# A change to a kernel

A Trainium2 kernel in raw Bass. Each change is traced through the code before it is run; then its result is given, and at the end why.

## The inputs

From the reference program:

~~~python
kernel_name = 'mk_gnn_resnorm_d2_gnn_r8_ce1a88'
~~~

The reference program's inputs, by name, type and shape:

~~~text
x: float32 [6250, 256]
src: int32 [206250]
dst: int32 [206250]
edge_attr_128: float32 [206250, 128]
edge_attr_64: float32 [206250, 64]
L0_gnn_W_message: float32 [320, 256]
L0_gnn_mlp_W0: float32 [256, 256]
L0_gnn_mlp_b0: float32 [256]
L0_gnn_mlp_W1: float32 [256, 256]
L0_gnn_mlp_b1: float32 [256]
L0_gnn_mlp_W2: float32 [256, 256]
L0_gnn_mlp_b2: float32 [256]
L0_gnn_ln_aggr_scale: float32 [256]
L0_gnn_ln_aggr_bias: float32 [256]
L0_gnn_ln_out_scale: float32 [256]
L0_gnn_ln_out_bias: float32 [256]
L1_gnn_w_W: float32 [256, 256]
L1_gnn_w_b: float32 [256]
L1_gnn_ew_W: float32 [128, 256]
L1_gnn_ew_b: float32 [256]
L1_gnn_a_W: float32 [768, 1]
L1_gnn_a_b: float32 [1]
~~~

## The kernel

This version passes the check below. Parts that the changes do not touch are left out, as marked.

~~~python
from contextlib import ExitStack
import concourse.bass as bass
from concourse import mybir
ALU = mybir.AluOpType
ACT = mybir.ActivationFunctionType
F32 = mybir.dt.float32
BF16 = mybir.dt.bfloat16
I32 = mybir.dt.int32
U32 = mybir.dt.uint32
U16 = mybir.dt.uint16
AX = mybir.AxisListType
P = 128
GC = 7
TURN = 4
L = 16
U = 2
TILES = L * U
EB = 4
SUMS = (5, 5, 5, 4, 4, 4, 4, 4)
HR = 4
SA = sum(SUMS)
NB_SUMS = len(SUMS)
# ... lines 23 to 37 left out
def build(nc, a, n_nodes, n_edges):
    z = sizes(n_nodes, n_edges)
    NT, NB, GP, RT, EP, NPM, NCH = (z[n] for n in ("tiles", "blocks", "gp", "rec_tiles", "passes", "most_passes", "chunks"))
    USED, NTA = z["used"], z["sum_tiles"]
    NH = NB + 1
    D = a["x"].shape[1]
    DE0 = a["edge64"].shape[2]
    W0 = D + DE0
    KC = D // P
    HW = D + 2
    NS = NT // L
    NGC = RT // GC
# ... lines 50 to 54 left out
    NBP = NB + NB % 2
# ... lines 56 to 60 left out
    with ExitStack() as top:
        def sb(name, shape, dt=F32, ctx=top):
            return ctx.enter_context(nc.sbuf_tensor(name, shape, dt))
        def sem(name, ctx=top):
# ... lines 65 to 73 left out
        pairs = [top.enter_context(nc.psum_tensor(f"bank{i}", [P, 1024], F32)) for i in range(4)]
        banks = [pairs[i // 2][:, i % 2 * 512:(i % 2 + 1) * 512] for i in range(8)]
        opened = sem("opened")
        def wait_alone(eng, *waits):
            waits = [(on, eng.to_reg(count)) for on, count in waits]
            eng.wait_ge(opened, 1)
            for on, count in waits:
                eng.wait_ge(on, count)
# ... lines 82 to 89 left out
        lane = sb("lane", [P, 1])
        ident = sb("ident", [P, P])
        ones = sb("ones", [P, P])
# ... lines 93 to 104 left out
        ones_bf = sb("ones_bf", [P, P], BF16)
# ... lines 106 to 109 left out
        mid = top.enter_context(ExitStack())
        hi_f = sb("hi_f", [P, NT], BF16, mid)
        key = sb("key", [P, 3, NT], BF16, mid)
        r_all = sb("r_all", [P, NT + TILES], F32, mid)
# ... lines 114 to 120 stand in the diff
            clear_after(ctx)
            dst_i = sb("dst_i", [P, NT], I32, ctx)
            hi_i = sb("hi_i", [P, NT], I32, ctx)
            low_i = sb("low_i", [P, NT], I32, ctx)
# ... lines 125 to 170 left out
            block_f = sb("block_f", [P, NPM + 1], F32, ctx)
# ... lines 172 to 187 left out
            PACK = 512 // NB
# ... lines 189 to 191 left out
            def _(sp):
                sp.dma_start(dst_g[:], a["dst_groups"]).then_inc(idx_in, 16)
                sp.dma_start(dst_i[:], a["dst"]).then_inc(idx_in, 16)
                sp.dma_start(hi_i[:], a["src"]).then_inc(idx_in, 16)
                sp.dma_start(src_i[:], a["src"][:, 0:NTA]).then_inc(idx_in, 16)
                sp.wait_ge(blank_ready, 1)
                for n in range(2):
                    sp.dma_start(recs[n * SPAN:(n + 1) * SPAN, :].rearrange("(p t) w -> p (t w)", p=P), blank[:]).then_inc(blanked, 16)
                sp.wait_ge(blanked, 2 * 16)
            @block.gpsimd
            def _(pool):
# ... lines 203 to 205 left out
                nc.gpsimd.iota(gnum_ci[:], pattern=[[1, max(NGC, NPM)]], base=0, channel_multiplier=0).then_inc(iota_done, 1)
# ... lines 207 to 210 left out
            def _(pe):
# ... lines 212 to 217 left out
                for g in range(NS):
                    pe.wait_ge(here_ready, g + 1)
                    bank, at = banks[g // PACK % 2], g % PACK * NB
# ... lines 221 to 226 left out
                nc.tensor.matmul(banks[2][:, 0:NGC], ones[0:NB, :], past[0:NB, :], start=True, stop=True).then_inc(sums_ready, 1)
            @block.scalar
            def _(act):
                for j in range(-(-NS // PACK)):
                    n = min(PACK, NS - j * PACK)
                    act.wait_ge(counted, j * PACK + n)
                    nc.scalar.copy(cnt_bc[:, j * PACK:j * PACK + n, :].rearrange("p g b -> p (g b)"),
                                   banks[j % 2][:, 0:n * NB]).then_inc(kept, 1)
            @block.vector
            def _(dve):
                done = [0]
                def link(ins):
                    done[0] += 1
                    ins.then_inc(dve_done, 1)
                    dve.wait_ge(dve_done, done[0])
# ... lines 242 to 320 left out
                link(v.tensor_scalar(done_p, gnum_c[:, 0:NPM], end_col[:, 0:1], None, ALU.is_ge))
                link(v.tensor_scalar(jumps_p, done_p, jump_col[:, 0:1], None, ALU.mult))
                v.memset(zrow[:], 0.0).then_inc(passed_ready, 1)
                link(v.memset(block_f[:, 0:1], float(NB)))
                link(v.tensor_scalar(edges_i, gnum_c[64:65, 0:NPM], float(EP + 1), None, ALU.min))
                for j, (n, c, many) in enumerate(PIECES):
                    dve.wait_ge(tables_ready, j + 1)
# ... lines 328 to 334 stand in the diff
                link(v.tensor_tensor(base_go[:, :, 1], block_f[:, 1:NPM + 1], block_f[:, 0:NPM], ALU.is_equal))
                link(v.tensor_scalar(base_go[:, :, 0], block_f[:, 1:NPM + 1], float(P), None, ALU.mult))
                for g in range(NS):
                    if g >= 2:
                        dve.wait_ge(counted, g - 1)
                    v.tensor_tensor(in_pairs(here[g % 2][:]), pairs_over(iota_b[:], L),
                                    over_pairs(hi_two[:, g * L:(g + 1) * L, :], NBP), ALU.is_equal).then_inc(here_ready, 1)
# ... lines 342 to 380 left out
                link(v.tensor_scalar(redo[:], over[:], float(NS - 1), 1.0, ALU.mult, ALU.add))
                dve.wait_ge(sums_ready, 1)
                link(v.tensor_scalar(end_col[:], cum[:, NB - 1:NB], float(TURN - 1), None, ALU.add))
                link(v.tensor_copy(turns_i[:], end_col[:]))
                link(v.tensor_scalar(turns_i[:], turns_i[:], TURN.bit_length() - 1, None, ALU.logical_shift_right))
                link(v.tensor_scalar(c_turns[:, 0:1], turns_i[:], 2, None, ALU.max))
                link(v.tensor_scalar(c_turns[:, 1:2], c_turns[:, 0:1], 1, None, ALU.subtract))
# ... lines 388 to 401 stand in the diff
            hot = [sb(f"hot{u}", [P, max(SUMS), P], F32, ctx) for u in range(HR)]
            picked = [sb(f"picked{j}", [P, max(SUMS)], I32, ctx) for j in range(NB_SUMS)]
            rel = sb("rel", [P, SA], F32, ctx)
            base_cur = sb("base_cur", [P, 1], F32, ctx)
            go = sb("go", [P, 1], F32, ctx)
            feats = sb("feats", [P, 2 * EB * P], F32, ctx)
            unused = sb("unused", [P, EB, D + 2], BF16, ctx)
# ... lines 409 to 415 left out
            hb = sb("hb", [P, TILES, NBP], BF16, ctx)
# ... lines 417 to 433 left out
            rstd = sb("rstd", [P, 1], F32, ctx)
            std = sb("std", [P, 1], F32, ctx)
            spare = sb("spare", [P, 1], F32, ctx)
            eps = [sb(f"eps{n}", [P, 1], F32, ctx) for n in range(3)]
            h_t = sb("h_t", [P, KC, P], F32, ctx)
            x1_cur = u_n
            x1_t = h_t
            tab = sb("tab", [P, HW], F32, ctx)
            p_cur = sb("p_cur", [P, 1], F32, ctx)
            w_in = sem("w_in", ctx)
            consts = sem("consts", ctx)
            dve_done = sem("dve_done2", ctx)
            f_in = [sem(f"f_in{k}", ctx) for k in range(2)]
            x_in = [sem(f"x_in{j}", ctx) for j in range(NB_SUMS)]
            e_in = [sem(f"e_in{j}", ctx) for j in range(NB_SUMS)]
# ... lines 449 to 458 stand in the diff
            SORT, TURNED, S_PS = banks[4][:, 0:3 * N2], banks[4][0:N2, 3 * N2:3 * N2 + P], banks[5][:, 0:W0]
            assert 3 * N2 + P <= 512
            Y0, LOG0, SUM0 = 2 * EB, EB, NB_SUMS
            STARTS = [sum(SUMS[:j]) for j in range(NB_SUMS)]
            BATCH = [j for j, n in enumerate(SUMS) for _ in range(n)]
            FIRST, LAST = 3, 30
            SUM_AT = [FIRST + s * (LAST - FIRST + 1) // SA for s in range(SA)]
# ... lines 466 to 471 stand in the diff
            def edges_at(eng, p):
                return eng.value_load(edges_i[:, bass.ds(p, 1)], min_val=0, max_val=EP + 1)
            @block.sync
            def _(sp):
                def load(dst, src):
                    sp.dma_start(dst, src).then_inc(w_in, 16)
                load(w_edge[:, 0:D], a["ew_W"])
                for n, name in enumerate(("a_tgt", "a_nbr", "a_edge")):
                    load(row[name], a["a_W"][n:n + 1, :].to_broadcast([P, D]))
                for name in ("w_b", "ew_b", "aggr_scale", "aggr_bias", "out_scale", "out_bias"):
                    load(row[name], a[name].to_broadcast([P, D]))
                load(ab_col[:], a["a_b"].to_broadcast([P, 1]))
                for c in range(KC):
                    load(w_msg[:, c, :], a["W_message"][c * P:(c + 1) * P, :])
                    load(w_node[:, c, :], a["w_W"][c * P:(c + 1) * P, :])
                    for n in range(3):
                        load(w_mlp[:, n, c, :], a[f"mlp_W{n}"][c * P:(c + 1) * P, :])
# ... lines 489 to 495 stand in the diff
                    sp.dma_start(x_blk[:], a["x"][bass.ds(d * P, P), :]).then_inc(nx["x"], 16)
                n = count_of(sp)
                with sp.Fori(0, n) as p:
                    load_x(p)
                    e = edges_at(sp, p)
                    t0 = tile_at(sp, p)
                    for c in range(TILES // EB):
                        sp.wait_ge(o["y_ready"], p * TILES + (c * EB - EB + Y0))
                        sp.dma_start(feats[:, c % 2 * EB * P:(c % 2 + 1) * EB * P],
                                     a["edge128"][:, bass.ds(e * (TILES * P) + c * EB * P, EB * P)]).then_inc(f_in[c % 2], 16)
                        j, at = c, STARTS[c]
# ... lines 507 to 513 stand in the diff
                p_ = nc.gpsimd
                def write(p, u):
                    wait_alone(pool, (o["rows_ready"], p * U + (u + 1)), (o["at_ready"], p * U + (u + 1)), (rows_out, p * (U * 16) + u * 16))
                    pool.indirect_dma_start(out=recs, out_offset=bass.IndirectOffsetOnAxis(ap=at_now[u][0:N2, :].bitcast(U32), axis=0),
                                            in_=out_rows[u][0:N2, :], in_offset=None).then_inc(rows_out, 16)
                def gathers(p, *batches):
                    for j in batches:
                        wait_alone(pool, (o["picked_ready"], p * NB_SUMS + (j + 1)), (o["summed"], p * NB_SUMS + (j + 1)))
                        for s in range(SUMS[j]):
                            pool.indirect_dma_start(
# ... lines 524 to 529 stand in the diff
                with pool.Fori(0, n) as p:
                    gathers(p, 0)
                    write(p, 0)
                    gathers(p, 1, 2)
                    write(p, 1)
                    gathers(p, 3, 4, 5, 6, 7)
                for m in range(2):
                    for u in range(U):
                        write(n + m, u)
                pool.wait_ge(rows_out, n * (U * 16) + 2 * U * 16)
# ... lines 540 to 557 stand in the diff
                            continue
                        j = BATCH[s]
                        if s == 0:
                            pe.wait_ge(nx["s"], p + 1)
# ... lines 562 to 566 left out
                        ins = mm(S_PS, hot[j % HR][:, s - STARTS[j], :], rows[:, s, :], start=(s == 0), stop=(s == SA - 1),
                                 skip_group_check=True)
                        if s == STARTS[j] + SUMS[j] - 1:
                            ins.then_inc(o["summed"], 1)
                def triangle(p):
                    pe.wait_ge(o["tot_ready"], p + 1)
                    pe.wait_ge(o["tri_kept"], p)
# ... lines 574 to 577 left out
                def sort(w, u, tiles):
# ... lines 579 to 583 left out
                    for t in tiles:
                        at = u * L + t
# ... lines 586 to 589 left out
                def turn_rows(w, u):
                    pe.wait_ge(o["packed"], w * U + (u + 1))
                    for n in range(3):
                        ins = mm(TURNED, sorted_bf[:, n, :], ident_bf[:], start=(n == 0), stop=(n == 2), skip_group_check=True)
                    ins.then_inc(o["turned"], 1)
                def turn_s(d):
                    pe.wait_ge(nx["s"], d + 1)
                    for c in range(KC):
                        nc.tensor.transpose(TR[:, c * P:(c + 1) * P], s_cur[:, c * P:(c + 1) * P], ident[:])
# ... lines 599 to 604 stand in the diff
                       stop=True).then_inc(nx["agg"], 1)
                def turn(out, src, done):
                    for c in range(KC):
                        ins = nc.tensor.transpose(out[:, c * P:(c + 1) * P], src(c), ident[:])
                    ins.then_inc(nx[done], 1)
                def layer(n, before):
                    def fn(d):
                        pe.wait_ge(nx[before], d + 1)
                        for m in range(KC):
                            out = YT[:, m * P:(m + 1) * P]
                            for c in range(KC):
                                mm(out, w_mlp[:, n, c, m * P:(m + 1) * P], h_t[:, c, :], start=(c == 0), stop=False)
                            ins = mm(out, ident[:], h_t[:, m, :], start=False, stop=True)
                        ins.then_inc(nx[f"y{n}"], 1)
                    return fn
                def turn_h0(d):
                    pe.wait_ge(nx["h0"], d + 1)
# ... lines 622 to 632 stand in the diff
                def hidden(d):
                    pe.wait_ge(nx["x1t"], d + 1)
                    for c in range(KC):
                        ins = mm(ND[:, 0:D], x1_t[:, c, :], w_node[:, c, :], start=(c == 0), stop=(c == KC - 1))
                    ins.then_inc(nx["hid"], 1)
                node = {3: turn_s, 6: messages, 12: turn_h0, 15: layer(0, "h0t"), 18: layer(1, "res0"), 21: back, 28: turn_x1, 31: hidden}
                def body(p):
                    for kk in range(TILES):
                        edge(p, kk)
                        add_rows(p, kk)
                        for u, first in enumerate((4, 13)):
                            if first <= kk < first + 4:
                                sort(p, u, tuple(range((kk - first) * 4, (kk - first) * 4 + 4)))
                        if kk in (10, 19):
                            turn_rows(p, (10, 19).index(kk))
                        if kk in node:
# ... lines 649 to 657 stand in the diff
                for u in range(U):
                    sort(n, u, tuple(range(L)))
                    turn_rows(n, u)
                for kk in sorted(node):
                    node[kk](n)
# ... lines 663 to 674 stand in the diff
                    for u in range(U):
                        ins = s.copy(hb[:, u * L:(u + 1) * L, 0:NB], hf[:, u::U, 1:L + 1].rearrange("p b t -> p t b"))
                    ins.then_inc(o["hb_ready"], 1)
                def keep_triangle(p):
                    act.wait_ge(o["tri_ready"], p + 1)
                    for u in range(U):
                        ins = s.copy(hf[:, u::U, 0], TRI[:, u * NB:(u + 1) * NB])
                    ins.then_inc(o["tri_kept"], 1)
                def pack(w, u):
                    act.wait_ge(o["sorted"], w * U + (u + 1))
                    s.copy(sorted_bf[:].rearrange("p n c -> p (n c)"), SORT).then_inc(o["packed"], 1)
                def keep_rows(w, u):
                    act.wait_ge(o["turned"], w * U + (u + 1))
                    act.wait_ge(rows_out, w * (U * 16) + (u + 1) * 16)
                    s.copy(out_rows[u][0:N2, :], TURNED).then_inc(o["rows_ready"], 1)
                def take_s(d):
                    act.wait_ge(nx["sps"], d + 1)
                    s.copy(s_t[:, 0:KC * P], TR[:, 0:KC * P])
                    s.copy(s_t[0:DE0, KC * P:(KC + 1) * P], TR[0:DE0, KC * P:(KC + 1) * P]).then_inc(nx["st"], 1)
                def take_h0(d):
                    act.wait_ge(nx["h0ps"], d + 1)
                    s.copy(h_t[:].rearrange("p c n -> p (c n)"), TR[:, 0:KC * P]).then_inc(nx["h0t"], 1)
                def take_x1(d):
                    act.wait_ge(nx["x1ps"], d + 1)
                    s.copy(x1_t[:].rearrange("p c n -> p (c n)"), YT).then_inc(nx["x1t"], 1)
# ... lines 700 to 706 stand in the diff
                def deviation(*norms):
                    def fn(d):
                        for n in norms:
# ... lines 710 to 732 stand in the diff
                    body(p)
# ... lines 734 to 742 stand in the diff
                done = [0]
                def link(ins):
                    done[0] += 1
# ... lines 746 to 752 stand in the diff
                link(v.memset(keep[:], 1.0))
# ... lines 754 to 762 stand in the diff
                dve.wait_ge(w_in, W_LOADS * 16)
                link(v.tensor_tensor_reduce(junk, w_edge[:, 0:D], row["a_edge"], 1.0, 0.0, ALU.mult, ALU.add,
                                            w_edge[:, D:D + 1]))
# ... lines 766 to 768 left out
                link(v.tensor_copy(b_edge[:, 0:D], row["ew_b"]))
                link(v.tensor_tensor_reduce(junk, row["ew_b"], row["a_edge"], 1.0, 0.0, ALU.mult, ALU.add,
                                            b_edge[:, D:D + 1]))
                link(v.tensor_scalar(w_edge[:, D:D + 1], w_edge[:, D:D + 1], SLOPE, None, ALU.mult))
# ... lines 773 to 778 stand in the diff
                    v.tensor_tensor(hf[:, :, 1:L + 1].rearrange("p (b u) t -> p b u t", u=U),
                                    hi_f[:, bass.ds(at, TILES)].rearrange("p (u t) -> p u t", u=U).unsqueeze(1).to_broadcast([P, NB, U, L]),
                                    iota_bt[:].rearrange("p b (u t) -> p b u t", u=U), ALU.is_equal).then_inc(o["hf_ready"], 1)
                def totals(p, n):
# ... lines 783 to 786 left out
                    else:
                        wait_alone(dve, (o["folded"], p * 2 + n))
                        low, high = fold[:, :, 0:wide], fold[:, :, wide:2 * wide]
                    v.tensor_tensor(fold[:, :, 0:wide], low, high, ALU.add).then_inc(o["folded" if n < 2 else "tot_ready"], 1)
                SCANS = tuple(NB * U * n // 4 for n in range(5))
                def scan(p, n):
                    if n == 0:
                        wait_alone(dve, (o["tri_kept"], p + 1))
                    flat, piece = "p b t -> p (b t)", slice(SCANS[n], SCANS[n + 1])
# ... lines 796 to 816 left out
                def rank_pairs(p):
                    wait_alone(dve, (o["ranked"], p * 2 + 1))
                    v.tensor_copy(rank_two[:], rank[:].unsqueeze(2).to_broadcast([P, TILES, 2])).then_inc(o["ranked"], 1)
                SLOT_TILES = TILES // 4
                def slots(p, n):
# ... lines 822 to 824 left out
                    v.tensor_tensor(in_pairs(slot[:, tiles, :]), pairs_over(one_up[:], SLOT_TILES), over_pairs(rank_two[:, tiles, :], P),
                                    ALU.is_equal).then_inc(o["slot_ready"], 1)
                def key_pairs(p, at):
                    v.tensor_copy(key_two[:], key[:, :, bass.ds(at, TILES)].unsqueeze(3).to_broadcast([P, 3, TILES, 2])
                                  ).then_inc(o["keys_ready"], 1)
                def tag_keys(p, n):
                    if n == 0:
                        wait_alone(dve, (o["keys_ready"], p + 1), (o["hb_ready"], p + 1), (o["sorted"], p * U + U))
# ... lines 833 to 835 left out
                def split_logits(w, at):
                    wait_alone(dve, (o["logit_ready"], w * TILES + LOG0))
                    v.tensor_tensor(r_rest[:], r_cur[:], r_cur[:].bitcast(BF16)[:, 1::2], ALU.subtract).then_inc(o["parts_ready"], 1)
                    v.tensor_copy(r_all[:, bass.ds(at, TILES)], r_cur[:])
                    v.tensor_copy(r_two[:, 0, :, :], upper(r_cur))
                    wait_alone(dve, (o["parts_ready"], w * 2 + 1))
                    v.tensor_copy(r_two[:, 1, :, :], upper(r_rest))
                    v.tensor_tensor(r_two[:, 2, :, :], r_rest[:].unsqueeze(2).to_broadcast([P, TILES, 2]), upper(r_rest), ALU.subtract
                                    ).then_inc(o["parts_ready"], 1)
                    wait_alone(dve, (o["parts_ready"], w * 2 + 2))
# ... lines 846 to 849 left out
                def place(w, u, e):
                    dve.wait_ge(rows_out, w * (U * 16) + (u + 1) * 16)
                    v.tensor_copy(at_now[u][:], at_all[:, bass.ds(e * U + u, 1)]).then_inc(o["at_ready"], 1)
                def edge(p, kk):
                    dve.wait_ge(o["y_ready"], p * TILES + (kk + 1 + Y0))
                    v.scalar_tensor_tensor(unused[:, kk % EB, :], banks[kk % EB][:, 0:D + 2], 0.0, a_relu[:], ALU.max, ALU.mult,
                                           accum_out=r_cur[:, kk:kk + 1]).then_inc(o["logit_ready"], 1)
                def pick(p, j, tile):
                    if not isinstance(p, int):
                        dve.wait_ge(o["summed"], p * NB_SUMS + (j + 1))
                    v.tensor_copy(picked[j][:, 0:SUMS[j]], src_i[:, bass.ds(tile + STARTS[j], SUMS[j])]).then_inc(o["picked_ready"], 1)
                def base_of(p):
                    v.tensor_copy(base_cur[:], base_go[:, bass.ds(p, 1), 0]).then_inc(o["base_ready"], 1)
                def local(p, tile):
                    wait_alone(dve, (o["base_ready"], p + 1))
                    v.tensor_scalar(rel[:], dst_f[:, bass.ds(tile, SA)], base_cur[:, 0:1], None, ALU.subtract
                                    ).then_inc(o["rel_ready"], 1)
                    wait_alone(dve, (o["rel_ready"], p + 1))
                def go_on(p):
                    v.tensor_copy(go[:], base_go[:, bass.ds(p, 1), 1]).then_inc(o["go_ready"], 1)
                def one_hot(p, j):
# ... lines 871 to 873 left out
                    at = STARTS[j]
                    v.tensor_tensor(hot[j % HR][:, 0:SUMS[j], :], iota[:].unsqueeze(1).to_broadcast(shape),
                                    rel[:, at:at + SUMS[j]].unsqueeze(2).to_broadcast(shape), ALU.is_equal).then_inc(o["hot_ready"], 1)
                def take_sums(p):
                    dve.wait_ge(o["summed"], p * NB_SUMS + (NB_SUMS + SUM0))
                    dve.wait_ge(nx["sps"], p + 1)
                    wait_alone(dve, (o["go_ready"], p + 1))
                    v.scalar_tensor_tensor(s_cur[:], s_cur[:], go[:, 0:1], S_PS, ALU.mult, ALU.add).then_inc(nx["s"], 1)
                NDV = 16
                count = [0]
                def step(d, ins):
                    count[0] += 1
                    ins.then_inc(nx["dve"], 1)
                    wait_alone(dve, (nx["dve"], d * NDV + count[0]))
                def measure(d):
                    step(d, v.bn_stats(stats[:], u2[:]))
                    v.bn_aggr(mv[:], stats[:]).then_inc(nx["var"], 1)
                def scaled(d, n):
                    dve.wait_ge(nx["std"], d * 3 + n + 1)
                    step(d, v.reciprocal(rstd[:], std[:]))
                def add_x(d):
                    dve.wait_ge(nx["agg"], d + 1)
# ... lines 896 to 898 left out
                def first_norm(d):
                    scaled(d, 0)
                    step(d, v.scalar_tensor_tensor(u2[:], u2[:], mv[:, 0:1], row["aggr_scale"], ALU.subtract, ALU.mult))
                    dve.wait_ge(nx["x1_out"], d * 16)
                    v.scalar_tensor_tensor(u_n[:], u2[:], rstd[:, 0:1], row["aggr_bias"], ALU.mult, ALU.add).then_inc(nx["h0"], 1)
                def residual(n):
                    def fn(d):
                        dve.wait_ge(nx[f"y{n}"], d + 1)
                        for m in range(KC):
                            ins = v.scalar_tensor_tensor(h_t[:, m, :], YT[:, m * P:(m + 1) * P], b_mlp[:, n, m:m + 1], h_t[:, m, :],
                                                         ALU.add, ALU.max)
                        ins.then_inc(nx[f"res{n}"], 1)
                    return fn
                def out_sum(d):
                    dve.wait_ge(nx["back"], d + 1)
                    step(d, v.tensor_tensor(u2[:], ND[:, 0:D], x_blk[:], ALU.add))
                    measure(d)
                def out_norm(d):
                    scaled(d, 1)
                    step(d, v.scalar_tensor_tensor(u2[:], u2[:], mv[:, 0:1], row["out_scale"], ALU.subtract, ALU.mult))
                    step(d, v.scalar_tensor_tensor(u2[:], u2[:], rstd[:, 0:1], row["out_bias"], ALU.mult, ALU.add))
                    step(d, v.tensor_tensor(u2[:], u2[:], x_blk[:], ALU.add))
# ... lines 921 to 927 stand in the diff
                    dve.wait_ge(nx["tab_out"], d * 16)
                    step(d, v.tensor_tensor(u2[:], ND[:, 0:D], row["w_b"], ALU.add))
                    step(d, v.scalar_tensor_tensor(tab[:, 0:D], u2[:], SLOPE, u2[:], ALU.mult, ALU.max))
                    step(d, v.tensor_tensor_reduce(u2[:], tab[:, 0:D], row["a_nbr"], 1.0, 0.0, ALU.mult, ALU.add,
                                                   tab[:, D:D + 1]))
# ... lines 933 to 940 stand in the diff
                def body(p, e, tile):
                    at = e * TILES
# ... lines 943 to 948 stand in the diff
                            find(p, at)
                        if 5 <= kk < 8:
                            totals(p, kk - 5)
# ... lines 952 to 980 left out
                        if kk == 26:
                            one_hot(p + 1, 0)
                        if kk == 28:
# ... lines 984 to 989 stand in the diff
                dve.sem_inc(o["slot_ready"], 4)
                dve.sem_inc(nx["s"], 1)
                for u in range(U):
# ... lines 993 to 1001 left out
                with dve.Fori(0, n) as p:
                    e = edges_at(dve, p)
                    tile = tile_at(dve, p + 1)
                    count[0] = 0
                    body(p, e, tile)
                e = edges_at(dve, n)
                split_logits(n, e * TILES)
                for m in range(3):
                    tag_logits(n, m)
# ... lines 1011 to 1018 stand in the diff
            hb = sb("hb_again", [P, L, NB], BF16, ctx)
            hf = sb("hf_again", [P, NB, L + 1], F32, ctx)
            keep = sb("keep_again", [P, NB, L + 1], BF16, ctx)
# ... lines 1022 to 1053 left out
            def _(dve):
# ... lines 1055 to 1059 left out
                def group(g):
                    count = [0]
                    def step(ins):
                        count[0] += 1
                        ins.then_inc(step_done, 1)
                        wait_alone(dve, (step_done, g * NG_STEPS + count[0]))
                    flat = "p b t -> p (b t)"
# ... lines 1067 to 1070 left out
                    v.tensor_copy(hb[:], hf[:, :, 1:L + 1].rearrange("p b t -> p t b")).then_inc(found, 1)
# ... lines 1072 to 1085 left out
                def again(q):
                    wait_alone(dve, (sorted_ready, q + 1))
                    v.tensor_tensor(slot[:], iota_one[:].unsqueeze(1).to_broadcast([P, L, P]),
                                    rank[:].unsqueeze(2).to_broadcast([P, L, P]), ALU.is_equal).then_inc(slot_ready, 1)
                    wait_alone(dve, (slot_ready, q * 2 + 1))
                    v.tensor_scalar(rank[:], rank[:], -float(P), None, ALU.add).then_inc(slot_ready, 1)
# ... lines 1092 to 1096 left out
            def _(pe):
                mm = nc.tensor.matmul
# ... lines 1099 to 1112 left out
            def _(act):
                s = nc.scalar
                def again(q):
                    act.wait_ge(sorted_ready, q + 2)
                    act.wait_ge(sent, q + 1)
                    s.copy(out_rows[0:N2, :], SORT).then_inc(rows_ready, 1)
                redone(act, lambda g: None, again)
            @block.gpsimd
            def _(pool):
                p = nc.gpsimd
                def group(g):
                    lo = pool.value_load(q_start[0:1, bass.ds(g, 1)], min_val=0, max_val=NS * (L + 1))
                    p.tensor_copy(rel[:], at_rel[:, bass.ds(g, 1)]).then_inc(place_step, 1)
                    p.tensor_copy(rem[:], left[:, bass.ds(g, 1)]).then_inc(place_step, 1)
# ... lines 1127 to 1153 left out
        with ExitStack() as ctx:
# ... lines 1155 to 1184 left out
            logit_ready = sems("lg_ready")
            x_ready = sems("x_ready")
            turned = sems("turned")
# ... lines 1188 to 1196 left out
            def back(i, u, n):
                return (i, u - n) if u >= n else (i - 1, u - n + TURN)
            def wait_group(eng, sems, i, u, n=0, step=(1, 1)):
                i, u = back(i, u, n)
                eng.wait_ge(sems[u], i * step[0] + step[1])
# ... lines 1202 to 1211 left out
            def block_of(eng, i, u):
                at = i.with_bounds(min_val=0, max_val=NGC // TURN - 1) if not isinstance(i, int) else i
                return eng.value_load(c_block[0:1, bass.ds(at * TURN + u, 1)], min_val=0, max_val=NB)
            def tile0(i, u):
                at = i.with_bounds(min_val=0, max_val=NGC // TURN - 1) if not isinstance(i, int) else i
                return at * (TURN * GC) + u * GC
            @block.sync
            def _(sp):
# ... lines 1220 to 1222 left out
                sp.dma_start(x1_all[:], x1_rows[0:NB * P, :].rearrange("(b p) w -> p b w", p=P)).then_inc(x1_in, 16)
                sp.wait_ge(decoded, 4)
                n = sp.value_load(c_turns[0:1, 0:1], min_val=2, max_val=NGC // TURN)
                with sp.Fori(0, n) as i:
                    for u in range(TURN):
                        sp.wait_ge(nbr_in[u], i * (GC * 16))
                        sp.dma_start(nbr_idx[u][:], nbr_all[:, bass.ds(tile0(i, u), GC)]).then_inc(idx_in[u], 16)
                sp.wait_ge(x1_in, 16)
# ... lines 1231 to 1242 left out
            def _(pe):
                mm = nc.tensor.matmul
                def row(i, u):
                    wait_group(pe, max_steps, i, u, step=DIAG)
                    mm(M_PS[u % 2][:, 0:P], ones[:], m_diag[u % 2][:], start=True, stop=True).then_inc(m_row[u], 1)
                def turn(i, u, first):
# ... lines 1249 to 1253 left out
                    ins.then_inc(turned[u], 1)
# ... lines 1255 to 1280 left out
            def _(act):
                s = nc.scalar
                def place_logits(i, u):
                    wait_group(act, logit_ready, i, u)
# ... lines 1285 to 1307 left out
            def _(dve):
# ... lines 1309 to 1312 left out
                for j, (n, c, many) in enumerate(CHUNKS):
                    dve.wait_ge(flipped, j + 1)
                    v.tensor_copy((code_i, r_at)[n][:, c * P:(c + many) * P], banks[j % 8][:, 0:many * P]).then_inc(split, 1)
# ... lines 1316 to 1328 left out
                def logits(i, u):
                    dve.wait_ge(nbr_in[u], (i + 1) * (GC * 16))
                    v.tensor_tensor(logit[u][:], r_at[:, bass.ds(tile0(i, u), GC)],
                                    nbr[:, u * GC:(u + 1) * GC, D], ALU.add).then_inc(logit_ready[u], 1)
                def maximum(i, u, first):
                    wait_group(dve, turned, i, u)
# ... lines 1335 to 1343 left out
                    v.tensor_tensor(m_rest[u][:], m_new[u][:], p_here, ALU.subtract).then_inc(max_steps[u], 1)
                    wait_group(dve, max_steps, i, u, step=REST)
                    v.tensor_scalar(m_diag[u % 2][:], ident[:], m_rest[u][:, 0:1], None, ALU.mult).then_inc(max_steps[u], 1)
                def below(i, u):
                    wait_group(dve, m_row, i, u)
                    group = w[:, u * GC:(u + 1) * GC, :]
                    v.tensor_tensor(group, group, M_PS[u % 2][:, 0:P].unsqueeze(1).to_broadcast([P, GC, P]),
                                    ALU.subtract).then_inc(below_ready[u], 1)
# ... lines 1352 to 1359 left out
                def step(i, u, first, ends):
                    early = isinstance(i, int)
# ... lines 1362 to 1371 left out
        with ExitStack() as ctx:
# ... lines 1373 to 1375 left out
            std = sb("std_f", [P, NB], F32, ctx)
            rstd = sb("rstd_f", [P, NB], F32, ctx)
# ... lines 1378 to 1396 left out
            def _(sp):
                for c, (b0, b1) in enumerate(SPANS):
                    sp.wait_ge(res_ready, c + 1)
# ... lines 1400 to 1403 left out
                    if b1 == NB:
                        sp.dma_start(a["out"][(NB - 1) * P:n_nodes, :], o_all[0:LAST, NB - 1, 0:D]).then_inc(out_done, 16)
                sp.wait_ge(out_done, (len(SPANS) + (1 if SPANS[-1][1] - SPANS[-1][0] > 1 else 0)) * 16)
# ... lines 1407 to 1412 left out
            def _(act):
# ... lines 1414 to 1419 left out
                def deviation(c):
                    b0, b1 = SPANS[c]
                    act.wait_ge(var_ready, c + 1)
                    s.activation(std[:, b0:b1], mv[:, b0:b1, 1], ACT.Sqrt, bias=eps[:, 0:1]).then_inc(std_ready, 1)
# ... lines 1424 to 1438 left out
            def _(dve):
# ... lines 1440 to 1454 left out
                def shifts(c):
                    b0, b1 = SPANS[c]
                    dve.wait_ge(std_ready, c + 1)
                    v.reciprocal(rstd[:, b0:b1], std[:, b0:b1]).then_inc(rstd_ready, 1)
# ... lines 1459 to 1483 left out
    ins = dict(
        x=np.pad(f["x"], ((0, none + P - n_nodes), (0, 0))),
        src=lanes(f["src"]),
        dst=lanes(f["dst"]),
        dst_groups=tiles.reshape(P, z["gp"], P),
        edge64=np.ascontiguousarray(e64.reshape(z["sum_tiles"], P, -1).transpose(1, 0, 2)),
# ... lines 1490 to 1504 left out
        ins[n] = f[f"L0_gnn_ln_{n}"].reshape(1, -1)
# ... lines 1506 to 1519 left out
~~~

## The check

Each version is built for the chip and then run in the instruction-level simulator with its race detector on. The run must end, and the outputs must be finite and agree with the reference within bounds. A version can fail by a data race, a semaphore race, a deadlock, NaN or inf, wrong values, a read of memory that it has not written, or a refusal by the build. The simulator fills memory that was never written with NaN and refuses most reads of bytes that still belong to an earlier tile.

## Change 1, to the kernel above

~~~diff
--- before.py
+++ after.py
@@ -114,7 +114,7 @@
         early = top.enter_context(ExitStack())
         dst_f = sb("dst_f", [P, NTA], F32, early)
         src_i = sb("src_i", [P, NTA], I32, early)
-        pass_tab = sb("pass_tab", [P, NPM + 1], I32, early)
+        pass_tab = sb("pass_tab", [P, NPM + 2], I32, early)
         block_i, tile_i, edges_i = pass_tab[0:1, :], pass_tab[32:33, 0:NPM], pass_tab[64:65, 0:NPM]
         base_go = sb("base_go", [P, NPM, 2], BF16, early)
         with ExitStack() as ctx:
@@ -328,7 +328,8 @@
                     out = block_f[:, c + 1:c + 1 + many] if n == 0 else jumps_p[:, c:c + many]
                     v.tensor_copy(out, banks[4 + j % 4][:, 0:many]).then_inc(tables_kept, 1)
                 dve.wait_ge(tables_kept, len(PIECES))
-                link(v.tensor_copy(block_i, block_f[0:1, :]))
+                link(v.memset(block_i[:, 0:1], NB))
+                link(v.tensor_copy(block_i[:, 1:NPM + 2], block_f[0:1, :]))
                 link(v.scalar_tensor_tensor(jumps_p, gnum_c[:, 0:NPM], float(SA), jumps_p, ALU.mult, ALU.add))
                 link(v.tensor_scalar(jumps_p, jumps_p, begin[:, 0:1], float(USED), ALU.add, ALU.min))
                 link(v.tensor_copy(tile_i, jumps_p[32:33, :]))
@@ -388,14 +389,14 @@
                 link(v.tensor_copy(c_block[:], banks[2][:, 0:NGC]))
         with ExitStack() as ctx:
             w_edge = sb("w_edge", [P, D + 2], F32, ctx)
-            b_edge = sb("b_edge", [P, D + 2], F32, ctx)
+            b_parts = sb("b_parts", [P, D + 2], BF16, ctx)
             row = {n: sb(f"row_{n}", [P, D], F32, ctx)[:] for n in
                    ("a_tgt", "a_nbr", "w_b", "aggr_scale", "aggr_bias", "out_scale", "out_bias")}
             ab_col = sb("ab_col", [P, 1], F32, ctx)
             w_msg = sb("w_msg", [P, KC + 1, D], F32, ctx)
             w_mlp = sb("w_mlp", [P, 3, KC, D], F32, ctx)
             b_mlp = sb("b_mlp", [P, 2, KC], F32, ctx)
-            b_out = sb("b_out", [1, D], F32, ctx)
+            b_out = sb("b_out", [P, D], F32, ctx)
             w_node = sb("w_node", [P, KC, D], F32, ctx)
             rows = sb("rows", [P, SA, W0], F32, ctx)
             row["a_edge"], row["ew_b"] = rows[:, 0, 0:D], rows[:, 1, 0:D]
@@ -449,10 +450,10 @@
             o = {n: sem(n, ctx) for n in (
                 "y_ready", "logit_ready", "hf_ready", "hb_ready", "tri_ready", "tri_kept", "scanned", "masked", "ranked",
                 "slot_ready", "tagged_ready", "sorted", "rows_ready", "at_ready", "summed", "hot_ready",
-                "picked_ready", "tot_ready", "base_ready", "rel_ready", "go_ready", "keys_ready", "folded", "packed", "turned", "parts_ready", "seeded", "primed")}
+                "picked_ready", "tot_ready", "base_ready", "rel_ready", "go_ready", "keys_ready", "folded", "packed", "turned", "parts_ready")}
             rows_out = sem("rows_out", ctx)
             nx = {n: sem("n_" + n, ctx) for n in (
-                "x", "s", "sps", "st", "agg", "h0", "h0ps", "h0t", "y0", "y1", "res0", "res1", "back", "x1", "x1ps", "x1t", "hid", "tab", "tab_out", "x1_out", "dve", "p", "var", "std")}
+                "x", "s", "sps", "st", "agg", "h0", "h0ps", "h0t", "y0", "y1", "res0", "res1", "back", "x1", "x1ps", "x1t", "hid", "tab", "tab_out", "x1_out", "biased", "dve", "p", "var", "std")}
             block = ctx.enter_context(nc.Block())
             TR, TRI = banks[6][:, 0:(KC + 1) * P], banks[6][:, (KC + 1) * P:(KC + 1) * P + NB * U]
             ND, YT = banks[7][:, 0:D], banks[7][:, D:2 * D]
@@ -466,6 +467,8 @@
             def count_of(eng):
                 return eng.value_load(passes[0:1, 0:1], min_val=EP, max_val=NPM - 1)
             def block_at(eng, p):
+                return eng.value_load(block_i[:, bass.ds(p + 1, 1)], min_val=0, max_val=NB)
+            def block_before(eng, p):
                 return eng.value_load(block_i[:, bass.ds(p, 1)], min_val=0, max_val=NB)
             def tile_at(eng, p):
                 return eng.value_load(tile_i[:, bass.ds(p, 1)], min_val=0, max_val=USED)
@@ -489,7 +492,7 @@
                 load(w_msg[0:DE0, KC, :], a["W_message"][D:D + DE0, :])
                 for n in range(2):
                     load(b_mlp[:, n, :], a[f"mlp_b{n}"])
-                load(b_out[:], a["mlp_b2"])
+                load(b_out[:], a["mlp_b2"].to_broadcast([P, D]))
                 def load_x(p):
                     sp.wait_ge(nx["x1"], p)
                     d = block_at(sp, p)
@@ -507,7 +510,7 @@
                         sp.wait_ge(o["summed"], p * NB_SUMS + (j + 1))
                         sp.dma_start(rows[:, at:at + SUMS[j], D:W0], a["edge64"][:, bass.ds(t0 + at, SUMS[j]), :]).then_inc(e_in[j], 16)
                 load_x(n)
-                wait_alone(sp, (nx["tab_out"], n * 16 + 16))
+                wait_alone(sp, (nx["tab_out"], n * 16 + 32))
             W_LOADS = 1 + 3 + 6 + 1 + KC * 5 + 1 + 3
             @block.gpsimd
             def _(pool):
@@ -524,6 +527,8 @@
                                 out=rows[:, STARTS[j] + s, 0:D], out_offset=None, in_=a["x"],
                                 in_offset=bass.IndirectOffsetOnAxis(ap=picked[j][:, s:s + 1].bitcast(U32), axis=0),
                             ).then_inc(x_in[j], 16)
+                p_.memset(tagged[:], 0.0)
+                p_.memset(hb[:], 0.0).then_inc(consts, 1)
                 for u in range(U):
                     p_.memset(out_rows[u][:], 0.0).then_inc(o["rows_ready"], 1)
                 n = count_of(pool)
@@ -540,18 +545,18 @@
             @block.tensor
             def _(pe):
                 pe.wait_ge(w_in, W_LOADS * 16)
-                pe.wait_ge(consts, 1)
+                pe.wait_ge(consts, 2)
                 mm = nc.tensor.matmul
                 def edge(p, kk):
                     c = kk // EB
                     if kk % EB == 0:
                         pe.wait_ge(f_in[c % 2], p * (TILES // EB // 2 * 16) + (c // 2 + 1) * 16)
                     if kk % 2 == 0:
-                        pe.wait_ge(o["seeded"], p * TILES + (kk + 2))
+                        pe.wait_ge(o["logit_ready"], p * TILES + (kk - EB + 2 + LOG0))
                     y = banks[kk % EB][:, 0:D + 2]
                     f0 = kk % (2 * EB)
-                    mm(y, feats[:, f0 * P:(f0 + 1) * P], w_edge[:], start=False, stop=True, skip_group_check=True
-                       ).then_inc(o["y_ready"], 1)
+                    mm(y, feats[:, f0 * P:(f0 + 1) * P], w_edge[:], start=True, stop=False)
+                    mm(y, ones_bf[:], b_parts[:], start=False, stop=True).then_inc(o["y_ready"], 1)
                 def add_rows(p, kk):
                     for s in range(SA):
                         if SUM_AT[s] != kk:
@@ -599,6 +604,7 @@
                     nc.tensor.transpose(TR[0:DE0, KC * P:(KC + 1) * P], s_cur[:, D:W0], ident[:]).then_inc(nx["sps"], 1)
                 def messages(d):
                     pe.wait_ge(nx["st"], d + 1)
+                    pe.wait_ge(nx["tab"], d + 1)
                     for c in range(KC):
                         mm(ND[:, 0:D], s_t[:, c * P:(c + 1) * P], w_msg[:, c, :], start=(c == 0), stop=False)
                     mm(ND[:, 0:D], s_t[0:DE0, KC * P:(KC + 1) * P], w_msg[0:DE0, KC, :], start=False,
@@ -622,11 +628,12 @@
                     turn(TR, lambda c: u_n[:, c * P:(c + 1) * P], "h0ps")
                 def back(d):
                     pe.wait_ge(nx["res1"], d + 1)
+                    pe.wait_ge(nx["biased"], d + 1)
                     for c in range(KC):
-                        mm(ND[:, 0:D], h_t[:, c, :], w_mlp[:, 2, c, :], start=(c == 0), stop=False, skip_group_check=True)
+                        mm(ND[:, 0:D], h_t[:, c, :], w_mlp[:, 2, c, :], start=False, stop=False, skip_group_check=True)
                     for c in range(KC):
-                        mm(ND[:, c * P:(c + 1) * P], h_t[:, c, :], ident[:], start=False, stop=False, skip_group_check=True)
-                    mm(ND[:, 0:D], ones[0:1, :], b_out[:], start=False, stop=True, skip_group_check=True).then_inc(nx["back"], 1)
+                        ins = mm(ND[:, c * P:(c + 1) * P], h_t[:, c, :], ident[:], start=False, stop=(c == KC - 1), skip_group_check=True)
+                    ins.then_inc(nx["back"], 1)
                 def turn_x1(d):
                     pe.wait_ge(nx["x1"], d + 1)
                     turn(YT, lambda c: x1_cur[:, c * P:(c + 1) * P], "x1ps")
@@ -649,9 +656,7 @@
                             node[kk](p)
                         if kk == 9:
                             triangle(p)
-                for b in range(EB):
-                    ins = mm(banks[b][:, 0:D + 2], ones[:], w_edge[:], start=True, stop=True)
-                ins.then_inc(o["primed"], 1)
+                mm(ND[:, 0:D], ones[:], w_node[:, 0, :], start=True, stop=True).then_inc(nx["hid"], 1)
                 n = count_of(pe)
                 with pe.Fori(0, n) as p:
                     body(p)
@@ -663,12 +668,8 @@
             @block.scalar
             def _(act):
                 act.wait_ge(w_in, W_LOADS * 16)
-                act.wait_ge(consts, 1)
+                act.wait_ge(consts, 2)
                 s = nc.scalar
-                AHEAD = 2
-                def seed(p, kk):
-                    act.wait_ge(o["logit_ready"], p * TILES + (kk - EB + 1 + LOG0))
-                    s.copy(banks[kk % EB][:, 0:D + 2], b_edge[:]).then_inc(o["seeded"], 1)
                 def narrow(p):
                     act.wait_ge(o["hf_ready"], p + 1)
                     act.wait_ge(o["tagged_ready"], p + 1)
@@ -700,7 +701,7 @@
                     at = block_at(act, d)
                     act.dma_start(x1_rows[bass.ds(at * P, P), :], x1_cur[:]).then_inc(nx["x1_out"], 16)
                 def take_p(d):
-                    at = block_at(act, d)
+                    at = block_before(act, d)
                     act.wait_ge(nx["tab"], d + 1)
                     act.dma_start(nodetab[bass.ds(at * P, P), :], tab[:]).then_inc(nx["tab_out"], 16)
                     s.activation(p_all[:, bass.ds(at, 1)], p_cur[:], ACT.Identity, bias=ab_col[:, 0:1]).then_inc(nx["p"], 1)
@@ -710,23 +711,23 @@
                             act.wait_ge(nx["var"], d * 3 + n + 1)
                             s.activation(std[:], mv[:, 1:2], ACT.Sqrt, bias=eps[n][:, 0:1]).then_inc(nx["std"], 1)
                     return fn
-                node = {4: take_s, 8: deviation(0), 13: take_h0, 23: deviation(1), 25: deviation(2), 29: take_x1, 31: take_p}
+                def bias_out(d):
+                    s.copy(ND[:, 0:D], b_out[:]).then_inc(nx["biased"], 1)
+                node = {4: take_s, 8: deviation(0), 9: bias_out, 13: take_h0, 23: deviation(1), 25: deviation(2), 29: take_x1}
                 def body(p):
                     for kk in range(TILES):
-                        seed(p, kk + AHEAD)
                         if kk in (8, 17):
                             pack(p, (8, 17).index(kk))
                         if kk in (11, 20):
                             keep_rows(p, (11, 20).index(kk))
                         if kk == 10:
                             keep_triangle(p)
+                        if kk == 5:
+                            take_p(p)
                         if kk in node:
                             node[kk](p)
                         if kk == 6:
                             narrow(p)
-                act.wait_ge(o["primed"], 1)
-                for kk in range(AHEAD):
-                    seed(0, kk)
                 n = count_of(act)
                 with act.Fori(0, n) as p:
                     s.activation(spare[:], eps[0][:], ACT.Sqrt)
@@ -734,9 +735,11 @@
                 for u in range(U):
                     pack(n, u)
                     keep_rows(n, u)
+                take_p(n)
                 for kk in sorted(node):
                     node[kk](n)
-                wait_alone(act, (nx["p"], n + 1), (nx["x1_out"], n * 16 + 16))
+                take_p(n + 1)
+                wait_alone(act, (nx["p"], n + 2), (nx["x1_out"], n * 16 + 16))
             @block.vector
             def _(dve):
                 v = nc.vector
@@ -746,7 +749,9 @@
                     ins.then_inc(dve_done, 1)
                     dve.wait_ge(dve_done, done[0])
                 flat = "p t n -> p (t n)"
-                junk = hot[0][:].rearrange(flat)[:, 0:D]
+                junk, part_f = hot[0][:].rearrange(flat)[:, 0:D], hot[0][:].rearrange(flat)[:, 0:D + 2]
+                b_edge = hot[1][:].rearrange(flat)[:, 0:D + 2]
+                part_bf = unused[:, 0, :]
                 link(v.memset(tab[:], 1.0))
                 for n, e in enumerate((LN_EPS, LN_EPS, RES_EPS)):
                     link(v.memset(eps[n][:], e))
@@ -754,9 +759,7 @@
                 link(v.memset(keep[:, :, 0:1], 0.0))
                 link(v.tensor_copy(iota_bt[:], iota_b[:, 0:NB].unsqueeze(2).to_broadcast([P, NB, TILES])))
                 link(v.memset(slot[:], 0.0))
-                link(v.memset(tagged[:], 0.0))
                 link(v.memset(hf[:], 0.0))
-                link(v.memset(hb[:], 0.0))
                 link(v.memset(r_cur[:], 0.0))
                 link(v.memset(r_rest[:], 0.0))
                 link(v.memset(s_cur[:], 0.0))
@@ -773,6 +776,13 @@
                 link(v.tensor_scalar(b_edge[:, D:D + 1], b_edge[:, D:D + 1], SLOPE, None, ALU.mult))
                 for t in (w_edge, b_edge):
                     link(v.tensor_scalar(t[:, D + 1:D + 2], t[:, D:D + 1], -1.0, None, ALU.mult))
+                link(v.memset(b_parts[:], 0.0))
+                for n in range(3):
+                    link(v.tensor_copy(part_bf, b_edge))
+                    link(v.tensor_copy(part_f, part_bf))
+                    link(v.tensor_tensor(b_edge, b_edge, part_f, ALU.subtract))
+                    link(v.tensor_scalar(rstd[:], lane[:, 0:1], float(n), None, ALU.is_equal))
+                    link(v.scalar_tensor_tensor(b_parts[:], part_f, rstd[:, 0:1], b_parts[:], ALU.mult, ALU.add))
                 v.memset(rstd[:], 0.0).then_inc(consts, 1)
                 def find(p, at):
                     dve.wait_ge(o["tri_ready"], p)
@@ -921,7 +931,7 @@
                     measure(d)
                 def last_norm(d):
                     scaled(d, 2)
-                    dve.wait_ge(nx["p"], d)
+                    dve.wait_ge(nx["p"], d + 1)
                     v.tensor_scalar(x1_cur[:], u2[:], mv[:, 0:1], rstd[:, 0:1], ALU.subtract, ALU.mult).then_inc(nx["x1"], 1)
                 def table(d):
                     dve.wait_ge(nx["hid"], d + 1)
@@ -933,8 +943,7 @@
                     step(d, v.tensor_tensor_reduce(u2[:], tab[:, 0:D], row["a_tgt"], 1.0, 0.0, ALU.mult, ALU.add,
                                                    p_cur[:]))
                     v.memset(stats[:], 0.0).then_inc(nx["tab"], 1)
-                    assert count[0] == NDV, count[0]
-                node = {6: add_x, 9: first_norm, 15: residual(0), 18: residual(1), 21: out_sum, 23: out_norm, 25: last_norm, 31: table}
+                node = {6: add_x, 9: first_norm, 15: residual(0), 18: residual(1), 21: out_sum, 23: out_norm, 25: last_norm}
                 SUM_KK = [SUM_AT[s] for s in STARTS]
                 pick_at = {(SUM_KK[j + 1] + 1 if j + 1 < NB_SUMS else TILES - 1): j for j in range(NB_SUMS)}
                 hot_at = {SUM_KK[j - 2] + 1: j for j in range(2, NB_SUMS)}
@@ -943,6 +952,8 @@
                     split_logits(p, at)
                     for kk in range(TILES):
                         edge(p, kk)
+                        if kk == 1:
+                            table(p)
                         if kk < 3:
                             tag_logits(p, kk)
                         if kk == 4:
@@ -984,6 +995,7 @@
                             one_hot(p + 1, 1)
                         if kk == 30:
                             take_sums(p)
+                dve.wait_ge(consts, 2)
                 dve.sem_inc(o["y_ready"], Y0)
                 dve.sem_inc(o["logit_ready"], LOG0)
                 dve.sem_inc(o["summed"], SUM0)
@@ -1011,8 +1023,11 @@
                 for u in range(U):
                     place(n, u, e)
                 count[0] = 0
+                table(n)
                 for kk in sorted(node):
                     node[kk](n)
+                count[0] = 0
+                table(n + 1)
         early.close()
         with ExitStack() as ctx:
             clear_after(ctx)
~~~

### Trace

1. Hunks in order.
- `pass_tab` gains a column. `block_i` gets NB at 0, and `block_f` moves to columns 1 to NPM+1.
- `b_edge` stops being its own tensor. `b_parts` (BF16) arrives, and `b_out` becomes [P, D].
- Semaphores `seeded` and `primed` go; `biased` arrives.
- `block_at` reads p+1, and `block_before` reads p.
- `b_out` is loaded broadcast, and the `tab_out` end count becomes n*16+32.
- GpSimd clears `tagged` and `hb` and increments `consts`; PE and ACT now wait for 2.
- `edge` becomes two matmuls per bank 0 to 3.
- `messages` waits on `tab`.
- `back` starts with `start=False`, waits on `biased`, and loses the ones-row matmul.
- The prologue primes ND in bank 7 and increments `hid`.
- ACT drops `seed`, adds `bias_out`, and runs `take_p` one pass late.
- DVE builds `b_parts` and runs `table` one pass late.

2. Do the shifted block indices hold? The old `block_at(p)` read `block_f[p]`; the new one reads `block_i[p+1]`, which is `block_f[p]`. `block_before(0)` is NB, and `block_before(p)` is `block_f[p-1]`. The largest index is n+1, at most NPM, in a row NPM+2 wide. The second copy has NPM+1 elements on each side, so the shift holds.

3. Is `b_parts` whole? `part_f`, `junk` and `b_edge` lie in `hot[0]` and `hot[1]`, each 640 wide against D+2, at most 258. Each `link` waits for its instruction. Round n rounds the remainder to bf16, subtracts it, and adds it on the lane equal to n. `lane` and `ones_bf` are filled in omitted lines; their names suggest the partition index and ones. With those contents, ones times three nonzero rows sums the three parts. `b_parts` is zeroed first, and `rstd` is cleared last with the `consts` increment.

4. Can `consts` be met early? There are two increments, one from GpSimd and one from DVE, and every printed wait asks for 2, so both are needed. The `tagged` clear precedes `hb` on GpSimd. Each core serves its own partitions in turn, so all shares of `hb` being finished implies `tagged` is finished. DVE also waits for 2 before its loop.

5. Does the edge pipeline reuse a bank early? PE waits for `logit_ready` at p*32 + kk - 4 + 2 + 4 = p*32 + kk + 2, starting from 4. At kk=0 it needs 2. At kk=4 it needs 6, so logits 0 and 1 have been read before banks 0 and 1 are rewritten. At p=1, kk=0 it needs 34, which is 30 logits, covering kk 28 and 29. At p=0, kk=30 it needs 32, which is 28 logits, covering 26 and 27. `y_ready` rises on the second matmul, and matmuls complete in order, so `feats` is free by then. The first matmul has `start=True` and nothing else printed in this block uses these banks, so the bias adds correctly.

6. Does the delayed table deadlock or race? `hid` is 1 after priming, so `table(0)` passes. `table(p)` needs p+1, supplied by `hidden(p-1)`. `messages(d)` waits for `tab` >= d+1, issued by DVE at kk=1 before `add_x` at kk=6. `take_p(d)` comes at ACT kk=5, before `last_norm(d)` needs `p` >= d+1. `p_cur` is rewritten by `table(d+1)` only after that wait. DMAs from `take_p(0)` through `take_p(n+1)` number n+2, giving n*16+32. Step counts regroup with table first in each pass; the epilogue resets before `table(n+1)`, giving targets (n+1)*16+k. The same calls per pass sum to the old NDV of 16. These counts agree.

7. Does `bias_out` collide in bank 7? It follows `deviation(0)`, which waits for `var` after `add_x` and `measure`; the read of ND is in omitted lines of `add_x`, ahead of that statistic. PE's next write to bank 7 is `layer(0)`, behind `h0t`, which ACT raises after `bias_out` on its FIFO. DVE's table read is ordered before `messages` through `tab`. No overlap is left.

8. Does `back` add onto the seeded ND? `YT` is `banks[7][:, D:2 * D]` and `ND` is `banks[7][:, 0:D]`: one bank. By the Trainium skill's PSUM page, a matmul with the start flag clears the written-bits of the entire 2 KiB bank over its quadrants, and a ScalarE write neither sets nor clears them. Following pass d:
- `messages` sets the bits on columns 0 to D-1.
- `bias_out` writes `b_out` as data only.
- `layer(0)` at kk=15 issues `mm(out, ..., start=(c == 0), ...)` on YT. This clears all bits of bank 7, those of ND included, and sets only YT's.
- `layer(1)` at kk=18 does the same again.
- `back` at kk=21 issues its c=0 matmul with `start=False` over ND. The bits are clear, so it overwrites the bias. The c=1 matmul, if KC is 2, and the identity matmuls then accumulate.

9. Does priming or another write restore the bits? The priming matmul runs once before the loop, and `messages` precedes the layers. Between `layer(1)` and `back` PE writes nothing else to ND. In the epilogue sorted(node) gives the same order. So ND holds h W2 + h without `mlp_b2` in every pass, first and last alike. The old ones-row matmul that added `b_out` is gone, and `out_sum` reads only `ND[:, 0:D]` plus `x_blk`.

10. Would the loss show? `out_sum` feeds two norms, then x1, the table and the outputs. A nonzero bias differing by column changes them finitely; a zero `mlp_b2` would hide it. The inputs' values are left out.

11. Weighing: the edge bias, block shift, delayed table and counts close. The lost output bias is deterministic and raises no race, since the semaphores order every access. The forecast is finite but wrong outputs, with doubt over the size of `mlp_b2` and over how far the simulator's clear reaches.

Verdict before the run: it gives wrong values (chance of passing: 30 in 100).

### Result

The version failed with a data race.

~~~text
PsumBankConflict: PSUM bank conflict (core 0): PE WRITE(bank3) and the earlier Activation READ(bank3) both use PSUM bank 6, partitions 0-31, and nothing orders them: the earlier instruction is Activation instruction #23 and engine PE is only synchronized with Activation instructions through #20.
Prior Instruction I-3464 : ACT TensorCopy out=[dt.bfloat16@hf_set+17:[[1666, 128], [34, 49]]] in=[dt.float32@bank3_set+433:[[1024, 128], [1, 49]]]  update:S[tri_kept]++1
Current Instruction I-3126 :  PE Matmult wait:S[n_h0]>=R[PE_tmp_2998] out=[dt.float32@bank3_set:[[1024, 128], [1, 128]]] in=[dt.float32@ident_set:[[128, 128], [1, 128]], dt.float32@u_n_set:[[256, 128], [1, 128]]] start_tensor_calc=True stop_tensor_calc=True is_transpose=True tile_size=(128, 128) tile_position=(0, 0) 
~~~

## Trying a fix

PE, in `turn_h0`, writes `TR` in bank 6 while the Activation copy of `TRI` at +433, in `keep_triangle`, is unordered before it. That is Activation #23; PE knows only #20. PE waits for `n_h0`, which DVE raises without needing that copy. Before, PE's `seeded` wait at kk 12 covered a seed issued at ACT kk 11, after `keep_triangle` at kk 10; `edge` now waits for `logit_ready` in its place. PE needs `tri_kept` at p + 1 before kk 12's write. The wait belongs in `body`, because the epilogue has no triangle and would hang in `turn_h0(n)`. Step 8's lost bias also needs mending: the layers' start flags clear bank 7's bits. Moving their output to `TR`, free after `h0t`, preserves ND's bits for `back`.

~~~diff
--- before.py
+++ after.py
@@ -618,5 +618,5 @@
                         pe.wait_ge(nx[before], d + 1)
                         for m in range(KC):
-                            out = YT[:, m * P:(m + 1) * P]
+                            out = TR[:, m * P:(m + 1) * P]
                             for c in range(KC):
                                 mm(out, w_mlp[:, n, c, m * P:(m + 1) * P], h_t[:, c, :], start=(c == 0), stop=False)
@@ -653,4 +653,6 @@
                         if kk in (10, 19):
                             turn_rows(p, (10, 19).index(kk))
+                        if kk == 12:
+                            pe.wait_ge(o["tri_kept"], p + 1)
                         if kk in node:
                             node[kk](p)
@@ -916,5 +918,5 @@
                         dve.wait_ge(nx[f"y{n}"], d + 1)
                         for m in range(KC):
-                            ins = v.scalar_tensor_tensor(h_t[:, m, :], YT[:, m * P:(m + 1) * P], b_mlp[:, n, m:m + 1], h_t[:, m, :],
+                            ins = v.scalar_tensor_tensor(h_t[:, m, :], TR[:, m * P:(m + 1) * P], b_mlp[:, n, m:m + 1], h_t[:, m, :],
                                                          ALU.add, ALU.max)
                         ins.then_inc(nx[f"res{n}"], 1)
~~~

`tri_kept` reaches p + 1 after ACT's last triangle copy, which needs only PE's kk 9 triangle, so the wait closes the conflict without a cycle. The layers then own bank 6 behind `h0t`, `res0` and `res1`, before the next `turn_s`. Bank 7 keeps the bits set by `messages`, so `back` adds to the bias. The remaining risk is another ordering that `seeded` supplied, likely around bank 4 in omitted lines. Passing is more likely than not. Chance of passing: 73 in 100.

The patched version passed the check.

The run confirms that the patched version passes; it was not run on a chip. The patch cures the race and gives up any start of `turn_h0` ahead of `keep_triangle`. The forecast's "needs only PE's kk 9 triangle" is too narrow: in ACT's FIFO the copy also stands behind `pack`, `take_p` and `deviation(0)`, with their waits. The lost bias is not shown by a run.

## Why change 1 failed

The rule, from the message and the Trainium skill's PSUM page, is that two engines must be ordered per bank and quadrant, even at disjoint columns. Before the change the order came from PE's `seeded` wait at kk 12, met by a `seed` standing behind `keep_triangle` in ACT's FIFO. By that page a chip would be harmed if the accesses overlap: `PSUM_COLLISION` and wrong data for the reader (not run).

The trace in hindsight. Step 5 followed the `logit_ready` wait that the change put in place of `seeded`, and tested it only for banks 0 to 3. Step 7 asked about bank 7 alone, and no step asked about order in bank 6. It was assumed that the removed wait protected only the edge banks. The printed `TR, TRI = banks[6]...`, `if kk == 10: keep_triangle(p)` and `node = {... 12: turn_h0 ...}` show what to ask. Step 11's claim that "the semaphores order every access" was therefore false.

The fault of steps 8 and 9 follows from the skill's written-bits rule: `layer` clears bank 7's bits, so `back` overwrites the bias. The race stopped the run first, so that fault was never run alone. The patched version does not have it: the layers write `TR` in bank 6, their start flags leave bank 7 alone, and `bias_out` and the `start=False` of `back` stay.

To carry over. When a change removes a wait between two engines, list every PSUM bank that both engines touch in the same quadrant, including regions that merely share a bank, and find for each the wait that still orders them.
